# A change to a kernel

A Trainium2 kernel in Tile. Each change is traced through the code before it is run; then its result is given, and at the end why.

## The inputs

From the reference program:

~~~python
kernel_name = 'mk_seq_preln_d2_jaxref_r8_d3afc8'
~~~

The reference program's inputs, by name, type and shape:

~~~text
L0_attn_x: float32 [8, 512, 128]
L0_attn_wq: float32 [128, 16, 64]
L0_attn_bq: float32 [16, 64]
L0_attn_wk: float32 [128, 16, 64]
L0_attn_bk: float32 [16, 64]
L0_attn_wv: float32 [128, 16, 64]
L0_attn_bv: float32 [16, 64]
L0_attn_wo: float32 [16, 64, 128]
L0_attn_bo: float32 [128]
L0_ffn_w_gate: float32 [352, 128]
L0_ffn_w_up: float32 [352, 128]
L0_ffn_w_down: float32 [128, 352]
L1_attn_Wq: float32 [128, 16, 8]
L1_attn_Wk: float32 [128, 16, 8]
L1_attn_Wv: float32 [128, 16, 8]
L1_attn_Wout: float32 [16, 8, 128]
L1_ffn_norm_w: float32 [128]
L1_ffn_w1: float32 [512, 128]
L1_ffn_w3: float32 [512, 128]
L1_ffn_w2: float32 [128, 512]
L1_ffn_gate_w: float32 [8, 128]
L1_ffn_a1: float32 [8, 16, 128]
L1_ffn_b1: float32 [8, 512, 16]
L1_ffn_a3: float32 [8, 16, 128]
L1_ffn_b3: float32 [8, 512, 16]
L1_ffn_a2: float32 [8, 16, 512]
L1_ffn_b2: float32 [8, 128, 16]
~~~

## The kernel

This version passes the check below. Parts that the changes do not touch are left out, as marked.

~~~python
from contextlib import ExitStack
import concourse.bass as bass
import concourse.tile as tile
from concourse import mybir
from concourse._compat import with_exitstack
from concourse.bass import ts
from concourse.masks import make_identity
F32 = mybir.dt.float32
F32R = mybir.dt.float32r
BF16 = mybir.dt.bfloat16
U32 = mybir.dt.uint32
AF = mybir.ActivationFunctionType
ALU = mybir.AluOpType
AX = mybir.AxisListType
P = 128
NB = 8
S = 512
NT = S // P
D = 128
HD0 = 1024
NC0 = HD0 // P
FF = 352
FP = 384
NF0 = FP // P
H1 = 16
NG = 4
E = 8
R = 16
FM = 512
NFM = FM // P
VW = 10
NEG = -1.0e30
class View:
    def __init__(self, buf, shape, path=()):
        self.buf, self.shape, self.path = buf, tuple(shape), path
    def _new(self, shape, *step):
        return View(self.buf, shape, (*self.path, step))
    def __getitem__(self, key):
        keys = key if isinstance(key, tuple) else (key,)
        shape, at = [], 0
        for k in keys:
            n = self.shape[at]
            if isinstance(k, slice):
                shape.append(len(range(*k.indices(n))))
            elif not isinstance(k, int):
                shape.append(k.size)
            at += 1
        return self._new((*shape, *self.shape[at:]), "__getitem__", (key,), {})
    def rearrange(self, pattern, **sizes):
        left, right = pattern.split("->")
        asked, at = dict(sizes), 0
        for group in _groups(left):
            n, free = self.shape[at], []
            for name in group:
                if name in sizes:
                    n //= sizes[name]
                else:
                    free.append(name)
            for name in free:
                sizes[name] = n
            at += 1
        shape = []
        for group in _groups(right):
            n = 1
            for name in group:
                n *= sizes[name]
            shape.append(n)
        return self._new(shape, "rearrange", (pattern,), asked)
    def unsqueeze(self, d):
        return self._new((*self.shape[:d], 1, *self.shape[d:]), "unsqueeze", (d,), {})
    def to_broadcast(self, shape):
        return self._new(shape, "to_broadcast", (list(shape),), {})
    def bitcast(self, dtype):
        return self._new(self.shape, "bitcast", (dtype,), {})
    def real(self):
        v = self.buf.place
        for name, a, k in self.path:
            v = getattr(v, name)(*a, **k)
        return v
# ... lines 80 to 93 left out
    def __init__(self, tag=None, place=None):
        self.tag, self.place = tag, place
        self.writer, self.readers = None, []
        self.first, self.users = None, {}
class Step:
    def __init__(self, number, engine, lane):
        self.number, self.engine, self.rank, self.lane = number, engine, 0.0, lane
        self.calls, self.needs, self.takes, self.uses = [], {}, [], {}
        self.cost, self.slow, self.port = 0.0, 0.0, False
        self.start = self.end = None
TWO_PORTS = ("tensor_tensor", "scalar_tensor_tensor", "tensor_scalar")
class Plan:
    HOP = {"tensor": 0.1, "gpsimd": 0.1, "vector": 0.1, "scalar": 0.1, "sync": 0.2}
    def __init__(self, nc):
        self.nc, self.steps, self.open = nc, [], None
        self.lane, self.tags, self.psum = None, {}, ()
        self.engines = {n: Engine(self, n) for n in (*self.HOP, "either")}
    def tag(self, name, places):
        self.tags[name] = list(places)
    def tile(self, tag, shape):
        buf = Buf(tag)
        place = self.tags[tag][0]
        v = View(buf, place.shape)
        whole = list(place.shape[1:])
        n, have = 1, 1
        for s in shape[1:]:
            n *= s
        for s in whole:
            have *= s
        if list(shape[1:]) != whole:
            if len(whole) > 1:
                names = " ".join(f"a{i}" for i in range(len(whole)))
                v = v.rearrange(f"p {names} -> p ({names})")
            if n != have:
                v = v[:, 0:n]
            if len(shape) > 2:
                names = [f"b{i}" for i in range(len(shape) - 1)]
                v = v.rearrange(
                    f"p ({' '.join(names)}) -> p {' '.join(names)}", **dict(zip(names, shape[1:]))
                )
        return v[0 : shape[0]] if shape[0] != P else v
    def fixed(self, place):
        return View(Buf(place=place), place.shape)
    def one_go(self):
        return OneGo(self)
    def together(self):
        return Together(self)
    def span(self, lane, low, high):
        return Span(self, lane, low, high)
    def add(self, engine, method, a, k):
        step = self.open
        if step is None:
# ... lines 146 to 162 left out
        elif engine in ("vector", "either") and method in TWO_PORTS and _free(out[0]) >= 64:
# ... lines 164 to 170 left out
    def reads(self, step, buf):
        assert buf.writer is not None or buf.tag is None
        if buf.writer is not None and buf.writer is not step:
            step.needs[buf.writer] = True
        buf.readers.append(step)
        self.used(step, buf)
    def writes(self, step, buf):
        for s in (buf.writer, *buf.readers):
            if s is not None and s is not step:
                step.needs[s] = True
        buf.writer, buf.readers = step, []
        if buf.first is None and buf.tag is not None:
            buf.first = step
            step.takes.append(buf)
        self.used(step, buf)
    def used(self, step, buf):
        buf.users[step] = True
        step.uses[buf] = True
    def ordered(self):
        free = {tag: list(range(len(places))) for tag, places in self.tags.items()}
        slots = {}
        left = {s: len(s.needs) for s in self.steps}
        then = {s: [] for s in self.steps}
        for s in self.steps:
# ... lines 195 to 197 left out
        for s in self.steps:
            for b in s.uses:
                users[b] = len(b.users)
        ready_at = {s: 0.0 for s in self.steps}
        waiting = {e: [] for e in self.engines}
# ... lines 203 to 205 left out
        turns = {}
        for s in sorted(self.steps, key=lambda s: (s.rank, s.number), reverse=True):
            for b in s.takes:
                turns.setdefault((s.lane, b.tag), []).append(b)
        busy = dict.fromkeys(self.engines, 0.0)
        port = 0.0
        ends = []
        now, done, order, stuck = 0.0, 0, [], False
        while done < len(self.steps):
            for e in self.HOP:
                while busy[e] <= now:
                    best, kept = None, set()
                    shared = waiting["either"] if e in ("vector", "gpsimd") else []
                    ready = [s for s in (*waiting[e], *shared) if ready_at[s] <= now]
                    for s in sorted(ready, key=lambda s: (s.rank, s.number)):
                        if s.port and port > now:
# ... lines 222 to 225 left out
                        if not all(
                            all(b in turns[s.lane, t][-len(bs) :] for b in bs)
                            for t, bs in asked.items()
                        ):
                            continue
                        if all(
                            (t not in kept or stuck) and len(free[t]) >= len(bs) for t, bs in asked.items()
                        ):
                            best = s
                            break
                        kept.update(asked)
                    if best is None:
                        break
                    s, stuck = best, False
                    waiting[s.engine].remove(s)
                    if s.engine == "either":
                        s.engine = e
                        s.cost = s.slow if e == "gpsimd" else s.cost
                    for b in s.takes:
                        slots[b] = free[b.tag].pop(0)
                        turns[s.lane, b.tag].remove(b)
                    s.start, s.end = now, now + s.cost + (2.0 if e == "sync" else 0.0)
                    busy[e] = now + s.cost
                    if s.port:
# ... lines 250 to 253 left out
                    for n in then[s]:
                        left[n] -= 1
                        hop = self.HOP[e] if n.engine != e or e == "sync" else 0.0
                        ready_at[n] = max(ready_at[n], s.end + hop)
                        if not left[n]:
                            waiting[n.engine].append(n)
            times = [t for t, _, _ in ends if t > now]
            times += [busy[e] for e in self.HOP if busy[e] > now]
            times += [port] if port > now else []
            times += [ready_at[s] for w in waiting.values() for s in w if ready_at[s] > now]
            if done < len(self.steps):
                assert times or not stuck, "no step can go on"
                stuck = not times
# ... lines 267 to 279 left out
    def issue(self):
        for s in self.ordered():
            for b in s.takes:
                b.place = self.tags[b.tag][self.slots[b]]
            e = getattr(self.nc, s.engine)
            for method, a, k in s.calls:
                if method is None:
                    continue
                a = [x.real() if isinstance(x, View) else x for x in a]
                k = {n: x.real() if isinstance(x, View) else x for n, x in k.items()}
                getattr(e, method)(*a, **k)
class OneGo:
    def __init__(self, plan):
        self.plan = plan
    def __enter__(self):
        p = self.plan
        assert p.open is None
        p.open = Step(len(p.steps), None, p.lane)
        p.steps.append(p.open)
    def __exit__(self, *_):
        self.plan.open = None
class Together:
    def __init__(self, plan):
        self.plan = plan
    def __enter__(self):
        self.first = len(self.plan.steps)
    def __exit__(self, *_):
        some = self.plan.steps[self.first :]
        for s in some[1:]:
            for n in s.needs:
                if n not in some:
                    some[0].needs[n] = True
class Span:
    def __init__(self, plan, lane, low, high):
        self.plan, self.lane, self.low, self.high = plan, lane, low, high
    def __enter__(self):
        self.plan.lane = self.lane
        self.first = len(self.plan.steps)
    def __exit__(self, *_):
        steps = self.plan.steps[self.first :]
        total, done = sum(s.cost for s in steps) or 1.0, 0.0
        for s in steps:
            s.rank = self.low + (self.high - self.low) * done / total
            done += s.cost
class Nc:
    def __init__(self, plan):
        for name, engine in plan.engines.items():
            setattr(self, name, engine)
class Engine:
    def __init__(self, plan, name):
        self.plan, self.name = plan, name
    def __getattr__(self, method):
        return lambda *a, **k: self.plan.add(self.name, method, a, k)
LAG = 1.0
DENSE = 1.1
def _free(v):
    n = 1
    for s in v.shape[1:]:
        n *= s
    return n
def cost(engine, method, out, ins, a, k):
    n = _free(out)
    wide = max([n] + [_free(v) for v in ins])
    if engine == "tensor":
        if method == "transpose":
            return 0.12
        lhs, rhs = (list(a) + [k.get("lhsT"), k.get("rhs")])[1:3]
        rows, cols, n = lhs.shape[0], _free(lhs), _free(rhs)
        if BF16 in (getattr(lhs, "dtype", None), getattr(rhs, "dtype", None)):
            return 0.08
        if rows == 32:
            return 0.055 + n * 0.125e-3
        if rows <= 64:
            return 0.09 + n * 0.25e-3
        if n < 16:
            return 0.2
        if cols < 64:
            return 0.035 + n * 0.42e-3
        return DENSE * (0.04 + n * 1.66e-3)
    if engine == "vector":
        if method == "reciprocal":
            return 0.06 + n * 6.3e-3
        if method == "tensor_scalar":
            return 0.14 + n * 0.57e-3
        if method == "bn_stats":
            return 0.21
        return 0.12 + wide * 1.05e-3
    if engine == "scalar":
        at_each = [k.get(w) for w in ("bias", "scale")]
        return 0.13 + wide * 0.79e-3 + sum(
            t for v, t in zip(at_each, (0.05, 0.1)) if v is not None and not isinstance(v, float)
        )
    if engine == "gpsimd":
        if method == "affine_select":
            return 0.42
        if method == "memset":
            return 0.12
        if k.get("op") == ALU.pow or ALU.pow in a:
            return 1.15
        return 0.1 + n * 2.3e-3
    return 0.62
LANES = ("linear", "fp4", "attention", "routing")
SBUF = (
    ("x", [P, NT, D], 6, F32),
    *((f"st {lane}", [P, NT, 6], 1, F32) for lane in LANES),
    *((f"mv {lane}", [P, NT, 2], 2, F32) for lane in LANES),
    *((f"s4 {lane}", [P, NT], 10, F32) for lane in LANES),
    ("s1", [P, 1], 8, F32),
    ("xn", [P, NT, D], 1, F32),
    ("xnT", [P, S], 1, F32),
    ("kf", [P, S], 2, F32),
    ("qf", [P, S], 7, F32),
    ("z", [P, S], 3, F32),
    ("r", [P, S], 1, F32),
    ("y", [P, S], 2, F32),
    ("wk_o", [P, D], 5, F32),
    ("xf", [P, NT, D], 2, F32),
    ("xfT", [P, S], 1, F32),
    ("sc", [P, 44], 4, F32),
    ("qa", [P, 704], 2, F32),
    ("h", [P, 2, FF], 2, F32),
    ("hq", [P, 2, FP], 2, F32),
    ("hqT", [P, NF0, P], 2, F32),
    ("xa", [P, NT, D], 1, F32),
    ("xr", [P, NT, D], 1, F32),
    ("xaT", [P, S], 1, F32),
    ("qk", [P, 2, S], 2, F32R),
    ("on", [P, NT, D], 1, F32),
    ("oT", [P, NT, P], 2, F32),
    ("mx", [P, 4, NT], 2, F32),
    ("m2", [P, 4, 2, NT], 2, F32R),
    ("mr", [32, P], 2, F32R),
    ("rz", [P, NT * 4], 2, F32),
    ("pr", [P, 2, S], 4, F32),
    ("tT", [P, S], 1, F32),
    ("pb", [P, NT, E], 1, F32),
    ("mk", [P, 2, S], 1, BF16),
    ("top", [P, 2, NT], 1, F32),
    ("oh", [P, NT, E], 2, F32),
    ("ohr", [P, NT, E, R], 1, BF16),
# ... lines 420 to 455 left out
):
    dev = tc.nc
    plan = Plan(dev)
    PSUM = bass.MemoryType.PSUM
    const = ctx.enter_context(tc.tile_pool(name="const", bufs=1))
    sums = ctx.enter_context(tc.tile_pool(name="sums", bufs=1, space=PSUM))
    def places(name, shape, count, dtype=F32, pool=None):
        plan.tag(name, [
            (pool or const).tile(list(shape), dtype, name=f"{name}_{i}", tag=f"{name}_{i}")
            for i in range(count)
        ])
    plan.psum = ("pair", "mid", "ahead")
    places("pair", [P, 2, 512], 2, pool=sums)
    places("mid", [P, 512], 1, pool=sums)
    places("ahead", [P, 512], 3, pool=sums)
    dev.vector.memset(plan.tags["mid"][0], 0.0)
    for name, shape, count, dtype in SBUF:
        places(name, shape, count, dtype)
    def load(name, src, queue=dev.sync):
        t = const.tile(list(src.shape), F32, name=name, tag=name)
        queue.dma_start(t, src)
        return t
    def load_x(b):
        t = plan.tile("x", [P, NT, D])
        if b == 0:
            plan.add("sync", None, (t,), {})
        else:
            plan.engines["sync"].dma_start(t, x[b].rearrange("(t p) d -> p t d", p=P))
        return t
    dev.sync.dma_start(plan.tags["x"][0], x[0].rearrange("(t p) d -> p t d", p=P))
    bqkv_sb = load("bqkv_sb", bqkv)
    wk_sb = load("wk_sb", wk)
    wv_sb = load("wv_sb", wv)
    wq_sb = load("wq_sb", wq)
    wo_sb = load("wo_sb", wo.rearrange("(c p) o -> p c o", p=P), dev.scalar)
    bo_sb = load("bo_sb", bo.rearrange("(o i) -> o i", i=1), dev.scalar)
    wst = plan.tags["um"][0].rearrange("p a b s -> p (a b s)")[:, 0 : 3 * NF0 * D].rearrange(
        "p (i c d) -> p i c d", i=3, c=NF0
    )
    dev.gpsimd.memset(wst[:, 0:2, 2, :], 0.0)
    dev.gpsimd.memset(wst[:, 2, 2, :], 0.0)
    for i, w in enumerate((w_gate, w_up)):
        dev.sync.dma_start(wst[:, i, 0:2, :], w[0:256].rearrange("(c p) d -> p c d", p=P))
        dev.sync.dma_start(wst[0:96, i, 2, :], w[256:FF])
    dev.sync.dma_start(wst[:, 2].rearrange("p c d -> p (c d)")[:, 0:FF], w_down)
    wide = plan.tags["act"][0].rearrange("p i (h c) -> p i h c", c=32)
    for i, w in enumerate((aq, ak)):
        dev.sync.dma_start(wide[:, i], w.rearrange("d (h c) -> d h c", c=32))
    aqk_sb = const.tile([P, 2, H1, 8], F32, name="aqk_sb", tag="aqk_sb")
    dev.gpsimd.tensor_copy(aqk_sb, wide[:, :, :, 0:8])
    aq_sb, ak_sb = (aqk_sb[:, i].rearrange("p h c -> p (h c)") for i in range(2))
    av_sb = load("av_sb", av)
    aout_sb = load("aout_sb", aout)
    one_row_sb = load("one_row_sb", one_row)
    nw_sb = load("nw_sb", norm_w)
    gw_sb = load("gw_sb", gwt)
    w1_sb = load("w1_sb", w1t)
    w3_sb = load("w3_sb", w3t)
    w2_sb = load("w2_sb", w2t.rearrange("(c p) d -> p c d", p=P))
    a1_sb = load("a1_sb", a1t)
    a3_sb = load("a3_sb", a3t)
    a2_sb = load("a2_sb", a2t.rearrange("(c p) e -> p c e", p=P))
    b1_sb = load("b1_sb", b1)
    b3_sb = load("b3_sb", b3)
    b2_sb = load("b2_sb", b2)
    ident = const.tile([P, P], F32, name="ident", tag="ident")
    make_identity(dev, ident)
    ident16 = const.tile([P, P], BF16, name="ident16", tag="ident16")
    dev.vector.tensor_copy(ident16, ident)
    mask_q = const.tile([P, P], BF16, name="mask_q", tag="mask_q")
    dev.gpsimd.memset(mask_q, 0.0)
    dev.gpsimd.affine_select(
        out=mask_q, in_=mask_q, pattern=[[-1, P]], compare_op=ALU.is_ge,
        fill=NEG, base=0, channel_multiplier=1,
    )
    neghalf = const.tile([P, NT], F32, name="neghalf", tag="neghalf")
    dev.gpsimd.memset(neghalf, -0.5)
    rank = const.tile([P, NT, E], F32, name="rank", tag="rank")
    for e in range(E):
        dev.gpsimd.memset(rank[:, :, e : e + 1], float(E - e))
    eps_sb = const.tile([P, 1], F32, name="eps_sb", tag="eps_sb")
    dev.gpsimd.memset(eps_sb, 1e-6)
    one_sb = const.tile([P, 1], F32, name="one_sb", tag="one_sb")
    dev.gpsimd.memset(one_sb, 1.0)
    vas = [const.tile([P, NT, H1, VW], F32, name=f"va{i}", tag=f"va{i}") for i in range(2)]
    for t in vas:
        dev.gpsimd.memset(t, 0.0)
        dev.gpsimd.memset(t[:, :, :, 8:9], 1.0)
    NKT = 4
    kTs = [const.tile([P, S], F32R, name=f"kT{i}", tag=f"kT{i}") for i in range(NKT)]
    qTs = [const.tile([P, S], F32R, name=f"qT{i}", tag=f"qT{i}") for i in range(NKT)]
    for some, value in ((kTs, 1.0), (qTs[1::2], 0.0)):
        for t in some:
            dev.vector.tensor_scalar(t, wq_sb[:, 0:S], 0.0, value, ALU.mult, ALU.add)
    wT = const.tile([P, 3, NF0, P], F32, name="wT", tag="wT")
    nc = Nc(plan)
    vas = [plan.fixed(t) for t in vas]
    kTs = [plan.fixed(t) for t in kTs]
    qTs = [plan.fixed(t) for t in qTs]
    wT = plan.fixed(wT)
    memory = ctx.enter_context(tc.tile_pool(name="memory", bufs=1, space=bass.MemoryType.DRAM))
    stacks = [
        plan.fixed(memory.tile([2, 4, P, S], F32, name=f"stacks{i}", tag=f"stacks{i}"))
        for i in range(2)
    ]
    wst = plan.fixed(wst)
    one_go, together, new = plan.one_go, plan.together, plan.tile
    xs = {}
    def rsqrt_plus(src, eps):
        t = new(f"s4 {plan.lane}", [P, NT])
        nc.vector.tensor_scalar(t, src, eps, None, ALU.add)
        o = new(f"s4 {plan.lane}", [P, NT])
        nc.gpsimd.tensor_tensor(o, t, neghalf, ALU.pow)
        return o
    def ln_stats(xt):
        st = new(f"st {plan.lane}", [P, NT, 6])
        mv = new(f"mv {plan.lane}", [P, NT, 2])
        for t in range(NT):
            nc.vector.bn_stats(st[:, t, :], xt[:, t, :])
        for t in range(NT):
            nc.vector.bn_aggr(mv[:, t, :], st[:, t, :])
        return mv, rsqrt_plus(mv[:, :, 1], 1e-5)
    def ln_apply(dst, xt, mv, rstd):
        off = new(f"s4 {plan.lane}", [P, NT])
        nc.vector.scalar_tensor_tensor(off, mv[:, :, 0], -1.0, rstd, ALU.mult, ALU.mult)
        for t in range(NT):
            nc.scalar.activation(
                dst[:, t, :], xt[:, t, :], AF.Identity,
                bias=off[:, t : t + 1], scale=rstd[:, t : t + 1],
            )
    def transposed(src, n, tag):
        pt = new(tag, [P, 512])
        with one_go():
            for t in range(n):
                nc.tensor.transpose(pt[:, ts(t, P)], src[:, t, :], ident)
        return pt[:, 0 : n * P]
    def normed_T(xt, tag, xn_tag, xnT_tag):
        xn = new(xn_tag, [P, NT, D])
        ln_apply(xn, xt, *ln_stats(xt))
        xnT = new(xnT_tag, [P, S])
        nc.scalar.copy(xnT, transposed(xn, NT, tag))
        return xnT
    def swish(dst, gate, up):
        nc.scalar.activation(dst, gate, AF.Tanh, scale=0.5)
        nc.vector.scalar_tensor_tensor(dst, dst, 1.0, gate, ALU.add, ALU.mult)
        nc.vector.scalar_tensor_tensor(dst, dst, 0.5, up, ALU.mult, ALU.mult)
    def linear_attention(b):
        xnT = normed_T(xs[b], "ahead", "xn", "xnT")
        def elu(c, i, w, tag, **accum):
            pw = new("ahead", [P, S])
            nc.tensor.matmul(pw, w[:, ts(c, P)], xnT, start=True, stop=True)
            f = new(tag, [P, S])
            bias = bqkv_sb[:, i, c : c + 1]
            nc.scalar.activation(f, pw, AF.Relu, bias=bias)
            nc.scalar.activation(pw, pw, AF.Exp, bias=bias)
            nc.vector.scalar_tensor_tensor(f, pw, -1.0, f, ALU.add, ALU.min, **accum)
            return f
        def features(c):
            ks, kv = new("s1", [P, 1]), new("s1", [P, 1])
            kf = elu(c, 1, wk_sb, "kf", accum_out=ks)
            nc.vector.tensor_scalar(ks, ks, float(S), None, ALU.add)
            pw = new("ahead", [P, S])
            nc.tensor.matmul(pw, wv_sb[:, ts(c, P)], xnT, start=True, stop=True)
            nc.vector.scalar_tensor_tensor(pw, kf, 1.0, pw, ALU.add, ALU.mult, accum_out=kv)
            nc.vector.scalar_tensor_tensor(
                kv, ks, bqkv_sb[:, 2, c : c + 1], kv, ALU.mult, ALU.add
            )
            qf = elu(c, 0, wq_sb, "qf")
            nc.scalar.activation(qf, qf, AF.Identity, bias=one_sb)
            z = new("z", [P, S])
            nc.scalar.activation(z, qf, AF.Identity, bias=eps_sb, scale=ks)
            wk_o = new("wk_o", [P, D])
            nc.scalar.activation(wk_o, wo_sb[:, c, :], AF.Copy, scale=kv)
            return qf, z, wk_o
        def products(c):
            (q0, z0, w0), (q1, z1, w1) = features(c), features(c + 1)
            r = new("r", [P, S])
            nc.either.tensor_tensor(r, z0, z1, ALU.mult)
            nc.either.tensor_tensor(q0, q0, z1, ALU.mult)
            nc.either.tensor_tensor(q1, q1, z0, ALU.mult)
            for part in (slice(0, 256), slice(256, S)):
                nc.vector.reciprocal(r[:, part], r[:, part])
            nc.either.tensor_tensor(q0, q0, r, ALU.mult)
            nc.either.tensor_tensor(q1, q1, r, ALU.mult)
            return [(w0, q0), (w1, q1)]
        return [p for c in range(0, NC0, 2) for p in products(c)]
    def linear_out(b, pairs):
        y = new("y", [P, S])
        for half in range(2):
            po = new("ahead", [P, S])
            with together():
                for i, (wk_o, qz) in enumerate(pairs[4 * half : 4 * half + 4]):
                    nc.tensor.matmul(po, wk_o, qz, start=(i == 0), stop=(i == 3))
            if half == 0:
                nc.scalar.activation(y, po, AF.Identity, bias=bo_sb)
            else:
                nc.vector.tensor_tensor(y, po, y, ALU.add)
        g = new("y", [P, S])
        nc.scalar.activation(g, y, AF.Square)
        nc.vector.tensor_scalar(g, g, 0.044715, 1.0, ALU.mult, ALU.add)
        nc.either.tensor_tensor(g, g, y, ALU.mult)
        nc.scalar.activation(g, g, AF.Tanh, scale=0.7978845608028654)
        nc.vector.scalar_tensor_tensor(g, g, 1.0, y, ALU.add, ALU.mult)
        pt = transposed(g.rearrange("p (t d) -> p t d", t=NT), NT, "ahead")
        xf = xs[b].rearrange("p t d -> p (t d)")
        nc.vector.scalar_tensor_tensor(xf, pt, 0.5, xf, ALU.mult, ALU.add)
    def quantised(dst, src):
        rows = dst.shape[1]
        n = src.shape[1]
        nb = n // 16
# ... lines 666 to 669 left out
        m = new("qa", [P, n])
        nc.vector.tensor_reduce(sc, src3, AX.X, ALU.max, apply_absolute_value=True)
        nc.vector.tensor_scalar(sc, sc, 1.0 / 6.0, 1e-12, ALU.mult, ALU.max)
        nc.vector.reciprocal(rs, sc)
        nc.vector.tensor_scalar(rs, rs, 1.0 - 2.0 ** -24, None, ALU.mult)
        nc.either.tensor_tensor(
            a.rearrange("p (k i) -> p k i", i=16), src3,
            rs.unsqueeze(2).to_broadcast([P, nb, 16]), ALU.mult,
        )
        nc.vector.tensor_scalar(
            m.bitcast(U32), a.bitcast(U32), 0x7F800000, None, ALU.bitwise_and
        )
        nc.vector.tensor_scalar(m, m, 1.0, 1.5 * 2.0 ** 22, ALU.max, ALU.mult)
        nc.either.tensor_tensor(a, a, m, ALU.add)
        nc.either.tensor_tensor(a, a, m, ALU.subtract)
        nc.either.tensor_tensor(
            dst, a.rearrange("p (a k i) -> p a k i", a=rows, i=16),
            sc.rearrange("p (a k) -> p a k", a=rows).unsqueeze(3).to_broadcast(
                [P, rows, nb // rows, 16]
            ),
            ALU.mult,
        )
    def fp4_weights():
        for i in range(3):
            wqt = new("hq", [P, NF0, D])
            quantised(
                wqt.rearrange("p (w c) (k i) -> p w (c k) i", w=1, i=16),
                wst[:, i].rearrange("p c d -> p (c d)"),
            )
            nc.scalar.copy(
                wT[:, i].rearrange("p c m -> p (c m)"), transposed(wqt, NF0, "ahead")
            )
    def fp4_feed_forward(b):
# ... lines 703 to 710 left out
        for half in range(2):
            h = new("h", [P, 2, FF])
            for j in range(2):
                t = 2 * half + j
                pg2 = new("pair", [P, 2, 512])
                pgu = [pg2[:, i, 0:FF] for i in range(2)]
                with one_go():
                    for i in range(2):
                        nc.tensor.matmul(
                            pgu[i], xqT[:, ts(t, P)],
                            wT[:, i].rearrange("p c m -> p (c m)")[:, 0:FF],
                            start=True, stop=True,
                        )
                swish(h[:, j, :], *pgu)
            hq = new("hq", [P, 2, FP])
            nc.gpsimd.memset(hq[:, :, FF:FP], 0.0)
            quantised(
                hq[:, :, 0:FF].rearrange("p t (k i) -> p t k i", i=16),
# ... lines 729 to 731 left out
            for j in range(2):
                hqT = new("hqT", [P, NF0, P])
                nc.scalar.copy(
                    hqT.rearrange("p c m -> p (c m)"),
                    transposed(
                        hq[:, j, :].rearrange("p (c m) -> p c m", c=NF0), NF0, "ahead"
                    ),
                )
                hqTs.append(hqT)
            pd = new("ahead", [P, 2, D])
            with together():
                for j in range(2):
                    for c in range(NF0):
                        nc.tensor.matmul(
                            pd[:, j, :], hqTs[j][:, c, :], wT[:, 2, c, :],
                            start=(c == 0), stop=(c == NF0 - 1),
                        )
            some = xs[b][:, 2 * half : 2 * half + 2, :]
            nc.vector.tensor_tensor(some, pd, some, ALU.add)
    def projected(b):
        xnT = normed_T(xs[b], "ahead", "xa", "xaT")
        pqk = new("pair", [P, 2, S])
        nc.tensor.matmul(pqk[:, 0, :], aq_sb, xnT, start=True, stop=True)
        nc.tensor.matmul(pqk[:, 1, :], ak_sb, xnT, start=True, stop=True)
        upper, lower = new("qk", [P, 2, S]), new("qk", [P, 2, S])
        nc.scalar.copy(upper, pqk)
        nc.vector.tensor_tensor(lower, pqk, upper.bitcast(F32), ALU.subtract)
        pv = new("ahead", [P, S])
        with one_go():
            for t in range(NT):
                nc.tensor.matmul(
                    pv[:, ts(t, P)], xnT[:, ts(t, P)], av_sb, start=True, stop=True
                )
        nc.scalar.copy(
            vas[b % 2].rearrange("p t h c -> p (t h) c")[:, :, 0:8],
            pv.rearrange("p (k c) -> p k c", c=8),
        )
        for c in range(4):
            with one_go():
                for which, half in enumerate((c // 2, c % 2)):
                    nc.sync.dma_start(
                        stacks[b % 2][which, c], (upper, lower)[half].bitcast(F32)[:, which, :]
                    )
    def duo(ts_, n, i):
        return ts_[(2 * n + i) % NKT]
    def stack(i, h):
        return slice(64 * h + 32 * i, 64 * h + 32 * i + 32)
    def spread(n):
        rows = 32 * (n % NG)
        for i in range(2):
            with one_go():
                for h in range(2):
                    mine = slice(rows + 16 * i + 8 * h, rows + 16 * i + 8 * h + 8)
                    for which, dst in enumerate((qTs, kTs)):
                        nc.sync.dma_start(
                            duo(dst, n, i).bitcast(F32)[stack(i, h), :],
                            stacks[n // NG % 2][which, :, mine, :],
                        )
    def largest(n, t, mx):
        w = (t + 1) * P
        pscs = [new("pair", [P, 2, 512]) for _ in range(2)]
        with one_go():
            for i, psc in enumerate(pscs):
                for h in range(2):
                    rows = stack(i, h)
                    nc.tensor.matmul(
                        psc[:, h, 0:w], duo(qTs, n, i)[rows, ts(t, P)],
                        duo(kTs, n, i)[rows, 0:w], start=True, stop=False,
                    )
            for psc in pscs:
                for h in range(2):
                    nc.tensor.matmul(
                        psc[:, h, ts(t, P)], ident16, mask_q, start=False, stop=True
                    )
        for i, psc in enumerate(pscs):
            nc.vector.tensor_reduce(
                mx[:, 2 * i : 2 * i + 2, t], psc[:, :, 0:w], AX.X, ALU.max, negate=True
            )
    def to_queries(n, mx):
        m2 = new("m2", [P, 4, 2, NT])
        nc.vector.tensor_copy(m2[:, :, 0, :], mx)
        nc.vector.tensor_tensor(m2[:, :, 1, :], mx, m2.bitcast(F32)[:, :, 0, :], ALU.subtract)
        pt = new("ahead", [P, S])
        nc.tensor.transpose(
            pt[0:32, 0:P], m2.bitcast(F32).rearrange("p j k t -> p (j k t)"), ident
        )
        mr = new("mr", [32, P])
        nc.scalar.copy(mr, pt[0:32, 0:P])
        with one_go():
            for j in range(4):
                i, h = j // 2, j % 2
                row = 64 * h + 32 * (1 - i)
                nc.sync.dma_start(
                    duo(qTs, n, i).bitcast(F32)[row : row + 2, :],
                    mr.bitcast(F32)[8 * j : 8 * j + 8, :],
                )
    def scores(n, t, i):
        w = S - t * P
        psc = new("pair", [P, 2, 512])
        with one_go():
            for h in range(2):
                rows = slice(64 * h, 64 * h + (64 if i else 34))
                nc.tensor.matmul(
                    psc[:, h, 0:w], duo(kTs, n, i)[rows, ts(t, P)],
                    duo(qTs, n, i)[rows, t * P : S], start=True, stop=True,
                )
        pr = new("pr", [P, 2, S])
        nc.scalar.activation(pr[:, :, 0:w], psc[:, :, 0:w], AF.Exp, scale=8.0 ** -0.5)
        nc.gpsimd.affine_select(
            out=pr[:, :, 0:P], in_=pr[:, :, 0:P], pattern=[[0, 2], [1, P]],
            compare_op=ALU.is_ge, fill=0.0, base=0, channel_multiplier=-1,
        )
        return pr
    def group(n, on):
        b, g = n // NG, n % NG
        more = n + 1 < NG * NB
        if more:
            begin(n + 1)
            mx = new("mx", [P, 4, NT])
        po = new("mid", [P, S])
        for t in range(NT):
            if more:
                largest(n + 1, t, mx)
            prs = [scores(n, t, i) for i in range(2)]
            with one_go():
                for j in range(4):
                    nc.tensor.matmul(
                        po[32 * j : 32 * j + VW, t * P : S], vas[b % 2][:, t, 4 * g + j, :],
                        prs[j // 2][:, j % 2, 0 : S - t * P],
                        start=(t == 0), stop=(t == NT - 1),
                    )
        if more:
            to_queries(n + 1, mx)
        oT = new("oT", [P, NT, P])
        nc.scalar.copy(oT.rearrange("p t q -> p (t q)"), po)
        pt = transposed(oT, NT, "ahead").rearrange("p (k c) -> p k c", c=32)
        rz = new("rz", [P, NT * 4])
        nc.vector.reciprocal(rz, pt[:, :, 8])
        nc.vector.tensor_tensor(
            on.rearrange("p t (h c) -> p t h c", c=8)[:, :, 4 * g : 4 * g + 4, :],
            pt.rearrange("p (t j) c -> p t j c", t=NT)[:, :, :, 0:8],
            rz.rearrange("p (t j) -> p t j", t=NT).unsqueeze(3).to_broadcast([P, NT, 4, 8]),
            ALU.mult,
        )
    def to_model(b, on):
        onT = new("oT", [P, NT, P]).rearrange("p t q -> p (t q)")
        nc.scalar.copy(onT, transposed(on, NT, "ahead"))
        pa = new("ahead", [P, NT, D])
        with one_go():
            for t in range(NT):
                nc.tensor.matmul(
                    pa[:, t, :], onT[:, ts(t, P)], aout_sb, start=True, stop=True
                )
        nc.vector.tensor_tensor(xs[b], pa, xs[b], ALU.add)
    def begin(n):
        if n % NG == 0:
            projected(n // NG)
        spread(n)
    def causal_attention(b):
        on = new("on", [P, NT, D])
        for n in range(NG * b, NG * b + NG):
            group(n, on)
        to_model(b, on)
    def first_maxima():
        begin(0)
        mx = new("mx", [P, 4, NT])
        for t in range(NT):
            largest(0, t, mx)
        to_queries(0, mx)
    given = {}
    def routed(b):
        mv, rstd = ln_stats(xs[b])
        ms = new(f"s4 {plan.lane}", [P, NT])
        nc.vector.tensor_tensor(ms, rstd, rstd, ALU.mult)
# ... lines 906 to 910 left out
        tT = new("tT", [P, S])
        nc.scalar.activation(tT, transposed(nx, NT, "ahead"), AF.Copy, scale=nw_sb)
        pg = new("ahead", [P, NT, E])
        with one_go():
            for t in range(NT):
                nc.tensor.matmul(pg[:, t, :], tT[:, ts(t, P)], gw_sb, start=True, stop=True)
        def per_expert(v):
            return v.unsqueeze(2).to_broadcast([P, NT, E])
        def reduced(src, op):
            o = new(f"s4 {plan.lane}", [P, NT])
            nc.vector.tensor_reduce(o, src, AX.X, op)
            return o
        pb = new("pb", [P, NT, E])
        nc.vector.tensor_tensor(pb, pg, per_expert(reduced(pg, ALU.max)), ALU.subtract)
        nc.scalar.activation(pb, pb, AF.Exp)
        gs = reduced(pb, ALU.add)
        nc.vector.reciprocal(gs, gs)
        nc.vector.tensor_tensor(pb, pb, per_expert(gs), ALU.mult)
        mk = new("mk", [P, 2, S])
        top = new("top", [P, 2, NT])
        for k in range(2):
            nc.vector.tensor_reduce(top[:, k, :], pb, AX.X, ALU.max)
            oh = new("oh", [P, NT, E])
            nc.vector.tensor_tensor(oh, pb, per_expert(top[:, k, :]), ALU.is_equal)
            nc.vector.tensor_tensor(oh, oh, rank, ALU.mult)
            nc.vector.tensor_tensor(oh, oh, per_expert(reduced(oh, ALU.max)), ALU.is_equal)
            if k == 0:
                nc.vector.scalar_tensor_tensor(pb, oh, -2.0, pb, ALU.mult, ALU.add)
            ohr = new("ohr", [P, NT, E, R])
            nc.vector.tensor_copy(ohr, oh.unsqueeze(3).to_broadcast([P, NT, E, R]))
            pm = new("ahead", [P, S])
            with one_go():
                for t in range(NT):
                    nc.tensor.matmul(
                        pm[:, ts(t, P)], ohr[:, t].rearrange("p e r -> p (e r)"), ident16,
                        start=True, stop=True,
                    )
            nc.scalar.copy(mk[:, k, :], pm)
        ws = new(f"s4 {plan.lane}", [P, NT])
        nc.vector.tensor_tensor(ws, top[:, 0, :], top[:, 1, :], ALU.add)
        nc.vector.reciprocal(ws, ws)
        nc.vector.tensor_tensor(top, top, ws.unsqueeze(1).to_broadcast([P, 2, NT]), ALU.mult)
        tw = new("tw", [P, 2, S])
        for k in range(2):
            ptw = new("ahead", [P, S])
            with one_go():
                for t in range(NT):
                    nc.tensor.transpose(
                        ptw[:, ts(t, P)], top[:, k, t : t + 1].to_broadcast([P, P]), ident
                    )
            nc.scalar.copy(tw[:, k, :], ptw)
        given[b] = (tT, mk, tw)
    def experts(b):
# ... lines 964 to 966 left out
        nc.vector.tensor_tensor(dm, mk[:, 1, :], mk[:, 0, :], ALU.subtract)
        for i, a in enumerate((a1_sb, a3_sb)):
            pu = new("ahead", [P, S])
            nc.tensor.matmul(pu, a, tT, start=True, stop=True)
            for k, m in enumerate((mk[:, 0, :], dm)):
                nc.vector.scalar_tensor_tensor(um[:, k, i, :], pu, 2.0, m, ALU.mult, ALU.mult)
        up = ((w1_sb, b1_sb), (w3_sb, b3_sb))
        acts = []
        for f in range(NFM):
            cols = ts(f, P)
            acts.append(new("act", [P, 2, S]))
            ph = [new("ahead", [P, 512]) for _ in range(2)]
            for k in range(2):
                with together():
                    for i, (w, bb) in enumerate(up):
                        if k == 0:
                            nc.tensor.matmul(ph[i], w[:, cols], tT, start=True, stop=False)
                        nc.tensor.matmul(
                            ph[i], bb[:, cols], um[:, k, i, :], start=False, stop=True,
                            skip_group_check=k == 1,
                        )
# ... lines 988 to 991 left out
        for k in range(2):
            pa = new("ahead", [P, S])
            with together():
                for f in range(NFM):
                    nc.tensor.matmul(
                        pa, a2_sb[:, f, :], acts[f][:, k, :], start=(f == 0), stop=(f == NFM - 1)
                    )
# ... lines 999 to 1001 left out
        for a in (*acts, am):
            nc.either.tensor_tensor(a[:, 0, :], a[:, 0, :], a[:, 1, :], ALU.add)
        for half in range(2):
            po = new("ahead", [P, 2, D])
            with together():
                for j in range(2):
                    cols = ts(2 * half + j, P)
                    for f in range(NFM):
                        nc.tensor.matmul(
                            po[:, j, :], acts[f][:, 0, cols], w2_sb[:, f, :],
                            start=(f == 0), stop=False,
                        )
                    nc.tensor.matmul(po[:, j, :], am[:, 0, cols], b2_sb, start=False, stop=True)
            some = xs[b][:, 2 * half : 2 * half + 2, :]
            nc.vector.tensor_tensor(some, po, some, ALU.add)
        nc.sync.dma_start(out[b].rearrange("(t p) d -> p t d", p=P), xs[b])
    def stage(lane, low, high, what, *args):
        with plan.span(lane, low, high):
            return what(*args)
# ... lines 1021 to 1040 left out
def _laid_out(v):
    import numpy as np
    v = {k: np.asarray(a) for k, a in v.items()}
    def heads(w):
        z = np.zeros((D, H1, 32), w.dtype)
        z[:, :, :8] = w
        return z.reshape(D, H1 * 32)
# ... lines 1048 to 1078 left out
def kernel(**inputs):
# ... lines 1080 to 1084 left out
    for i, a in enumerate(_laid_out(inputs)):
        a = np.ascontiguousarray(a)
        arrays[f"in_{i}"] = a
        args.append(
            nc.dram_tensor(f"in_{i}", a.shape, mybir.dt.from_np(a.dtype), kind="ExternalInput").ap()
        )
    args.append(nc.dram_tensor("out_0", (NB, S, D), F32, kind="ExternalOutput").ap())
# ... lines 1092 to 1095 left out
~~~

## The check

Each version is built for the chip and then run in the instruction-level simulator with its race detector on. The run must end, and the outputs must be finite and agree with the reference within bounds. A version can fail by a data race, a semaphore race, a deadlock, NaN or inf, wrong values, a read of memory that it has not written, or a refusal by the build. The simulator fills memory that was never written with NaN and refuses most reads of bytes that still belong to an earlier tile. Tile gives a tile its slot at its first write; tiles of one tag take their slots in the order in which the code first writes them, while other ready work may be reordered; a deadlock over slots is found when the kernel is built.

## Change 1, to the kernel above

~~~diff
--- before.py
+++ after.py
@@ -348,7 +348,7 @@
         if BF16 in (getattr(lhs, "dtype", None), getattr(rhs, "dtype", None)):
             return 0.08
         if rows == 32:
-            return 0.055 + n * 0.125e-3
+            return 0.055 + n * 0.225e-3
         if rows <= 64:
             return 0.09 + n * 0.25e-3
         if n < 16:
@@ -371,7 +371,7 @@
         )
     if engine == "gpsimd":
         if method == "affine_select":
-            return 0.42
+            return 0.12 + n * 1.2e-3
         if method == "memset":
             return 0.12
         if k.get("op") == ALU.pow or ALU.pow in a:
@@ -544,9 +544,8 @@
     NKT = 4
     kTs = [const.tile([P, S], F32R, name=f"kT{i}", tag=f"kT{i}") for i in range(NKT)]
     qTs = [const.tile([P, S], F32R, name=f"qT{i}", tag=f"qT{i}") for i in range(NKT)]
-    for some, value in ((kTs, 1.0), (qTs[1::2], 0.0)):
-        for t in some:
-            dev.vector.tensor_scalar(t, wq_sb[:, 0:S], 0.0, value, ALU.mult, ALU.add)
+    for t in kTs:
+        dev.vector.tensor_scalar(t, wq_sb[:, 0:S], 0.0, 1.0, ALU.mult, ALU.add)
     wT = const.tile([P, 3, NF0, P], F32, name="wT", tag="wT")
     nc = Nc(plan)
     vas = [plan.fixed(t) for t in vas]
@@ -774,8 +773,8 @@
                     )
     def duo(ts_, n, i):
         return ts_[(2 * n + i) % NKT]
-    def stack(i, h):
-        return slice(64 * h + 32 * i, 64 * h + 32 * i + 32)
+    def stack(h):
+        return slice(64 * h, 64 * h + 32)
     def spread(n):
         rows = 32 * (n % NG)
         for i in range(2):
@@ -784,28 +783,34 @@
                     mine = slice(rows + 16 * i + 8 * h, rows + 16 * i + 8 * h + 8)
                     for which, dst in enumerate((qTs, kTs)):
                         nc.sync.dma_start(
-                            duo(dst, n, i).bitcast(F32)[stack(i, h), :],
+                            duo(dst, n, i).bitcast(F32)[stack(h), :],
                             stacks[n // NG % 2][which, :, mine, :],
                         )
+    def shared(t_cols):
+        return ((0, 1),) if t_cols <= 256 else ((0,), (1,))
     def largest(n, t, mx):
         w = (t + 1) * P
-        pscs = [new("pair", [P, 2, 512]) for _ in range(2)]
-        with one_go():
-            for i, psc in enumerate(pscs):
-                for h in range(2):
-                    rows = stack(i, h)
-                    nc.tensor.matmul(
-                        psc[:, h, 0:w], duo(qTs, n, i)[rows, ts(t, P)],
-                        duo(kTs, n, i)[rows, 0:w], start=True, stop=False,
-                    )
-            for psc in pscs:
+        for some in shared(w):
+            k = len(some)
+            psc = new("pair", [P, 2, 512])
+            heads = psc[:, :, 0 : k * w].rearrange("p h (i k) -> p h i k", i=k)
+            with one_go():
+                for at, i in enumerate(some):
+                    for h in range(2):
+                        nc.tensor.matmul(
+                            heads[:, h, at, :], duo(qTs, n, i)[stack(h), ts(t, P)],
+                            duo(kTs, n, i)[stack(h), 0:w], start=(at == 0), stop=False,
+                            skip_group_check=True,
+                        )
                 for h in range(2):
                     nc.tensor.matmul(
-                        psc[:, h, ts(t, P)], ident16, mask_q, start=False, stop=True
+                        heads[:, h, :, ts(t, P)], ident16,
+                        mask_q.unsqueeze(1).to_broadcast([P, k, P]), start=False, stop=True,
+                        skip_group_check=True,
                     )
-        for i, psc in enumerate(pscs):
             nc.vector.tensor_reduce(
-                mx[:, 2 * i : 2 * i + 2, t], psc[:, :, 0:w], AX.X, ALU.max, negate=True
+                mx[:, 2 * some[0] : 2 * some[-1] + 2, t].rearrange("p (i h) -> p h i", i=k),
+                heads, AX.X, ALU.max, negate=True,
             )
     def to_queries(n, mx):
         m2 = new("m2", [P, 4, 2, NT])
@@ -820,28 +825,39 @@
         with one_go():
             for j in range(4):
                 i, h = j // 2, j % 2
-                row = 64 * h + 32 * (1 - i)
+                row = 64 * h + 32
                 nc.sync.dma_start(
                     duo(qTs, n, i).bitcast(F32)[row : row + 2, :],
                     mr.bitcast(F32)[8 * j : 8 * j + 8, :],
                 )
-    def scores(n, t, i):
+    def scores(n, t):
         w = S - t * P
-        psc = new("pair", [P, 2, 512])
-        with one_go():
-            for h in range(2):
-                rows = slice(64 * h, 64 * h + (64 if i else 34))
-                nc.tensor.matmul(
-                    psc[:, h, 0:w], duo(kTs, n, i)[rows, ts(t, P)],
-                    duo(qTs, n, i)[rows, t * P : S], start=True, stop=True,
-                )
-        pr = new("pr", [P, 2, S])
-        nc.scalar.activation(pr[:, :, 0:w], psc[:, :, 0:w], AF.Exp, scale=8.0 ** -0.5)
-        nc.gpsimd.affine_select(
-            out=pr[:, :, 0:P], in_=pr[:, :, 0:P], pattern=[[0, 2], [1, P]],
-            compare_op=ALU.is_ge, fill=0.0, base=0, channel_multiplier=-1,
-        )
-        return pr
+        heads = {}
+        for some in shared(w):
+            k = len(some)
+            psc = new("pair", [P, 2, 512])
+            with one_go():
+                for at, i in enumerate(some):
+                    for h in range(2):
+                        rows = slice(64 * h, 64 * h + 34)
+                        nc.tensor.matmul(
+                            psc[:, h, w * at : w * at + w], duo(kTs, n, i)[rows, ts(t, P)],
+                            duo(qTs, n, i)[rows, t * P : S], start=True, stop=True,
+                        )
+            pr = new("pr", [P, 2, k, w])
+            nc.scalar.activation(
+                pr.rearrange("p h k w -> p h (k w)"), psc[:, :, 0 : k * w], AF.Exp,
+                scale=8.0 ** -0.5,
+            )
+            first = pr.rearrange("p h k w -> p (h k) w")[:, :, 0:P]
+            nc.gpsimd.affine_select(
+                out=first, in_=first, pattern=[[0, 2 * k], [1, P]],
+                compare_op=ALU.is_ge, fill=0.0, base=0, channel_multiplier=-1,
+            )
+            for at, i in enumerate(some):
+                for h in range(2):
+                    heads[2 * i + h] = pr[:, h, at, :]
+        return heads
     def group(n, on):
         b, g = n // NG, n % NG
         more = n + 1 < NG * NB
@@ -852,12 +868,12 @@
         for t in range(NT):
             if more:
                 largest(n + 1, t, mx)
-            prs = [scores(n, t, i) for i in range(2)]
+            prs = scores(n, t)
             with one_go():
                 for j in range(4):
                     nc.tensor.matmul(
                         po[32 * j : 32 * j + VW, t * P : S], vas[b % 2][:, t, 4 * g + j, :],
-                        prs[j // 2][:, j % 2, 0 : S - t * P],
+                        prs[j],
                         start=(t == 0), stop=(t == NT - 1),
                     )
         if more:
~~~

### Trace

1. The hunks in order.
- `cost`: two timing estimates change; the issue order in `ordered` is touched, and with it the engine of each `either` step and the places taken.
- Init: the fill of `qTs[1::2]` with 0.0 goes; `kTs` still get 1.0.
- `stack(h)`: rows 64h..64h+31 for both i; `spread` writes `qTs` and `kTs` there.
- `shared`, `largest`: for w ≤ 256 both i share one "pair" tile [P,2,512]; `start=(at == 0)`; a broadcast `mask_q`; a rearranged `mx` output.
- `to_queries`: maxima go to rows 64h+32, 64h+33.
- `scores`: 34 rows for every i; shared "pair" tile for w ≤ 256; "pr" shaped [P,2,k,w]; `affine_select` over 2k blocks.
- `group`: `prs[j]` feeds the matmul into `po`.

2. Removed zero fill. Does anything read an unwritten row of `qTs`? `largest` reads `stack(h)`: rows 0..31 and 64..95, written by `spread`. `scores` reads `slice(64 * h, 64 * h + 34)`: rows 0..33 and 64..97. Rows 32, 33, 96, 97 come from `to_queries`, `[row : row + 2, :]` with `row = 64 * h + 32`. `first_maxima` does this for n=0, `group(n)` for n+1. `duo` gives tiles 0,1 for n=0, tiles 2,3 for n=1, tiles 2,3 for n=31. In `kTs`, rows 32, 33, 96, 97 are never overwritten by `spread` and keep 1.0, so the negated maximum is added once as high plus low part. Rows 34..63 and 98..127 of `qTs` are no longer read. The removed VectorE fills ordered later writes to those tiles, which Tile tracks anew.

3. `largest`, host code. `psc` is a `View` from `plan.tile`; `heads` is a `View`, sliced then rearranged with `"p h (i k) -> p h i k", i=k`. At t=0: w=128, k=2, shape [128,2,2,128]. At t=1: w=256, [128,2,2,256], filling each 2 KiB bank h. At t=2 and t=3: k=1, [128,2,1,384] and [128,2,1,512], two tiles in turn. `mask_q` is a real tile: it is made by `const.tile` and is not wrapped by `plan.fixed`. Are `.unsqueeze(1).to_broadcast(...)` available on it directly? Elsewhere these methods are often applied after a `__getitem__` or `rearrange` step (`View.real` replays a path that starts with a slice or reshape, for example `top[:, k, t : t + 1]`). Some cases start on a bare place, for example `rs.unsqueeze(2)` or `ws.unsqueeze(1)`. For `ws = new("s4 ...", [P, NT])` the shape equals the place's shape, so `tile` returns a path-free `View`, and `real` calls `unsqueeze` on the bare tile. The call is therefore available on a bare tile.

4. `largest`, written bits. The Trainium skill, "PSUM — Partial Sum Buffer", states that a first matmul clears the bits of the whole bank on the quadrants it writes, and that a matmul without the flag overwrites where the bit is clear and adds where it is set. At t=0, bank h: at=0 has `start=True`, clears the bank, writes columns 0..127. At=1 has `start=False`, columns 128..255, bits clear, so it overwrites. The mask matmul covers `heads[:, h, :, ts(0, P)]`, columns 0..255, all set, so it adds. At t=1: at=0 writes 0..255, at=1 writes 256..511, and the mask adds to 128..255 and 384..511. All outputs span 128 partitions. This is the idiom of one first flag per bank with disjoint columns; the sums are right.

5. Mask operand. The moving operand is bf16 [128,k,128] with step 0 in the middle dimension, 256 columns at most, and the output is a two-run pattern inside one bank. The partition step is unchanged. The Trainium skill does not say whether a zero step is accepted on a moving matmul operand. The column count stays under 512 and the element counts match. This stays a build risk.

6. Row tiles in `largest`. Before, the four (i,h) used rows 0, 64, 32, 96 and four banks. Now h=0 uses row tile 0 into bank 0 and h=1 uses row tile 64 into bank 1. The same page warns against different row tiles writing one bank at once. Both writes into bank h from the score matmuls come from the same rows `stack(h)`, so sharing the bank adds no such pair. The 128-row mask matmul follows in the same bank; it uses all array rows, overlapping the 32-row tile, and the Trainium skill, "TensorE: Matmul & The Clock Gate", states that matmuls start and end in program order.

7. Maxima. For k=2, `mx[:, 0:4, t]` is [128,4], viewed `p (i h) -> p h i`, so element (h,i) lands at 2i+h. `to_queries` reads `i, h = j // 2, j % 2`, which agrees. For k=1, some=(1,): `mx[:, 2:4, t]` becomes [128,2,1]. The input has four dimensions and `AX.X` reduces the last. All 16 entries of `mx` are written before `tensor_copy` reads them.

8. `scores`. At t=0 and t=1: w=512, 384, two "pair" tiles and two "pr" tiles. At t=2: w=256, columns 0..255 and 256..511. At t=3: w=128, columns 0..255. Each matmul has `start=True, stop=True`; the second clears bits only, and the first result remains as data for ScalarE. Bank h receives only rows 64h..64h+33. The activation reads `psc[:, :, 0 : k * w]`, every column of which was written.

9. "pr" layout. The place holds 1024 elements per partition. `new("pr", [P, 2, k, w])` needs 1024, 768, 1024, 512 for t=0..3; `tile` flattens, cuts and reshapes. Both `p h (k w)` and `p (h k) w` merge contiguous dimensions. `first` is [128,2k,128], matching `pattern=[[0, 2 * k], [1, P]]`. `heads[2 * i + h] = pr[:, h, at, :]` is [128,w], matching `po[..., t * P : S]`, and index j=2i+h equals the old `prs[j // 2][:, j % 2]`. The new `cost` line uses `n`, defined at the top of `cost`.

10. Slots. A `largest` step now takes one "pair" place where it took two; "pr" needs at most two of four places per t. Each "pair" of `largest` and `scores` is released by a reduce or activation that needs no further "pair". Demand only falls. Parts of `ordered` and `add` are left out. Every access is issued under Tile, which draws dependencies in issue order, and `reads`/`writes` keep the data order whatever the costs say.

11. Weighing. No unwritten read, wrong index or accumulation fault follows from the printed lines. The remaining risks, in order: the build refusing the zero-step moving operand or the two-run PSUM output, then the race detector on the shared banks. The riskiest new access is the at=1 matmul with `start=False` into `heads[:, h, 1, :]`; `start=(at == 0)` on the at=0 matmul of the same bank closes it. The version is expected to pass.

Verdict before the run: it passes the check (chance of passing: 77 in 100).

### Result

The version passed the check. It also gave the right result on a Trainium2 chip.

## Why change 1 passed

A near version failed with a data race:

~~~text
PsumBankConflict: PSUM bank conflict (core 0): PE WRITE(pair_1_62) and the earlier PE WRITE(pair_1_62) both use PSUM bank 2, partitions 0-31, and nothing orders them: the earlier instruction is PE instruction #187 and engine PE is only synchronized with PE instructions through #181. PSUM collision: two Tensor Engine matmuls from different row tiles (stationary operands at SBUF partitions 0 and 32, tiling mode 32x128) write the same PSUM bank quadrant (partitions 0-127 and 0-127) without ordering. The PE array runs different row tiles of one tiling mode concurrently; on trn2 this is NRT error 1004 (PSUM_COLLISION) at 4 or more fp32 columns per matmul and silently wrong sums at 1-2 columns.
[cut]
~~~

From that version to this one (the hunks that bear on the fault; 3 others are left out):

~~~diff
--- before.py
+++ after.py
@@ -775,6 +774,6 @@
     def duo(ts_, n, i):
         return ts_[(2 * n + i) % NKT]
-    def stack(i, h):
-        return slice(64 * h + 32 * i, 64 * h + 32 * i + 32)
+    def stack(h):
+        return slice(64 * h, 64 * h + 32)
     def spread(n):
         rows = 32 * (n % NG)
@@ -785,54 +784,32 @@
                     for which, dst in enumerate((qTs, kTs)):
                         nc.sync.dma_start(
-                            duo(dst, n, i).bitcast(F32)[stack(i, h), :],
+                            duo(dst, n, i).bitcast(F32)[stack(h), :],
                             stacks[n // NG % 2][which, :, mine, :],
                         )
+    def shared(t_cols):
+        return ((0, 1),) if t_cols <= 256 else ((0,), (1,))
     def largest(n, t, mx):
         w = (t + 1) * P
-        if w <= 256:
+        for some in shared(w):
+            k = len(some)
             psc = new("pair", [P, 2, 512])
+            heads = psc[:, :, 0 : k * w].rearrange("p h (i k) -> p h i k", i=k)
             with one_go():
-                for i in range(2):
+                for at, i in enumerate(some):
                     for h in range(2):
-                        rows = stack(i, h)
                         nc.tensor.matmul(
-                            psc[:, h, w * i : w * i + w], duo(qTs, n, i)[rows, ts(t, P)],
-                            duo(kTs, n, i)[rows, 0:w], start=True, stop=False,
+                            heads[:, h, at, :], duo(qTs, n, i)[stack(h), ts(t, P)],
+                            duo(kTs, n, i)[stack(h), 0:w], start=(at == 0), stop=False,
+                            skip_group_check=True,
                         )
-                    if i == 0:
-                        nc.tensor.matmul(
-                            psc[:, 0, ts(t, P)], ident16, mask_q, start=False, stop=True
-                        )
-                nc.tensor.matmul(
-                    psc[:, 0, w + t * P : 2 * w], ident16, mask_q, start=False, stop=True
-                )
-                both = psc[:, 1, 0 : 2 * w].rearrange("p (i k) -> p i k", i=2)
-                nc.tensor.matmul(
-                    both[:, :, ts(t, P)], ident16,
-                    mask_q.unsqueeze(1).to_broadcast([P, 2, P]), start=False, stop=True,
-                )
-            nc.vector.tensor_reduce(
-                mx[:, :, t].rearrange("p (i h) -> p h i", i=2),
-                psc[:, :, 0 : 2 * w].rearrange("p h (i k) -> p h i k", i=2),
-                AX.X, ALU.max, negate=True,
-            )
-            return
-        pscs = [new("pair", [P, 2, 512]) for _ in range(2)]
-        with one_go():
-            for i, psc in enumerate(pscs):
-                for h in range(2):
-                    rows = stack(i, h)
-                    nc.tensor.matmul(
-                        psc[:, h, 0:w], duo(qTs, n, i)[rows, ts(t, P)],
-                        duo(kTs, n, i)[rows, 0:w], start=True, stop=False,
-                    )
-            for psc in pscs:
                 for h in range(2):
                     nc.tensor.matmul(
-                        psc[:, h, ts(t, P)], ident16, mask_q, start=False, stop=True
+                        heads[:, h, :, ts(t, P)], ident16,
+                        mask_q.unsqueeze(1).to_broadcast([P, k, P]), start=False, stop=True,
+                        skip_group_check=True,
                     )
-        for i, psc in enumerate(pscs):
             nc.vector.tensor_reduce(
-                mx[:, 2 * i : 2 * i + 2, t], psc[:, :, 0:w], AX.X, ALU.max, negate=True
+                mx[:, 2 * some[0] : 2 * some[-1] + 2, t].rearrange("p (i h) -> p h i", i=k),
+                heads, AX.X, ALU.max, negate=True,
             )
     def to_queries(n, mx):
@@ -849,5 +826,5 @@
             for j in range(4):
                 i, h = j // 2, j % 2
-                row = 64 * h + 32 * (1 - i)
+                row = 64 * h + 32
                 nc.sync.dma_start(
                     duo(qTs, n, i).bitcast(F32)[row : row + 2, :],
@@ -863,5 +840,5 @@
                 for at, i in enumerate(some):
                     for h in range(2):
-                        rows = slice(64 * h, 64 * h + (64 if i else 34))
+                        rows = slice(64 * h, 64 * h + 34)
                         nc.tensor.matmul(
                             psc[:, h, w * at : w * at + w], duo(kTs, n, i)[rows, ts(t, P)],
~~~

The likeliest break is where `largest` packs both i into one "pair" tile for w ≤ 256, so bank h takes two score matmuls. The Trainium skill, "PSUM — Partial Sum Buffer", states the deciding rule: different row tiles must not write one bank at the same time, and software must keep them apart. The message agrees with it.

In the near version, `stack(i, h)` starts at row `64 * h + 32 * i`. Writes to `psc[:, h, w * i : w * i + w]` for h=0 therefore came from stationary operands at partitions 0 (i=0) and 32 (i=1), the pair the message names for `pair_1_62`. The 128-row mask matmul under `if i == 0:` stood between them and was not counted as ordering them. For h=1 the rows would be 64 and 96 (not in the printed part of the message). The original kernel used the same `stack(i, h)` safely, because `pscs` gave each (i, h) its own bank.

Here `stack(h)` returns `slice(64 * h, 64 * h + 32)` for both i, so the score matmuls into bank h come from one row tile. `start=(at == 0)` clears the bank's bits once, so the mask adds to both halves. `row = 64 * h + 32` and the 34-row slice keep reads of `qTs` on written rows.

The trace in hindsight. Step 6 decided it: both score writes into bank h come from `stack(h)`, which avoids the fault the near version shows. Its last sentence leaned on program order of matmuls for the mask matmul; the message shows program order does not by itself separate row tiles of one tiling mode; the 128-row mask matmul is of another mode than the 32-row score matmuls, and the runs passed with that pair. Step 11 named the `start=False` write as riskiest, ahead of the row-tile sharing. The passes in the simulator and on the chip settle step 5's doubt about the zero-step `mask_q` operand and the two-run output. Step 3 inferred `unsqueeze` on a bare tile soundly from `ws`, whose lines are printed; its other example, `rs`, has its lines left out; step 10 rested partly on `ordered` and `add`.

To carry over. When a change packs several small-K matmuls into one PSUM bank, list the start partition of each stationary operand per bank, since writes from different row tiles of one tiling mode into one bank × quadrant need explicit ordering, unless they are moved to one row tile or to separate banks or quadrants. Check too that only the first matmul into the bank carries `start=True` if a later one adds to both parts.
